# A change to a kernel

A Trainium2 kernel in raw Bass. Each change is traced through the code before it is run; then its result is given, and at the end why.

## The inputs

From the reference program:

~~~python
kernel_name = 'mk_seq_preln_d1_jaxref_r8_72e79f'
~~~

The reference program's inputs, by name, type and shape:

~~~text
L0_attn_x: float32 [2, 1024, 128]
L0_attn_W_attn: float32 [128, 384]
L0_attn_b_attn: float32 [384]
L0_attn_W_proj: float32 [128, 128]
L0_attn_b_proj: float32 [128]
L0_ffn_Wg: float32 [8, 128]
L0_ffn_W1: float32 [8, 512, 128]
L0_ffn_b1: float32 [8, 512]
L0_ffn_Wo: float32 [128, 256]
L0_ffn_bo: float32 [128]
~~~

## The kernel

This version passes the check below. Parts that the changes do not touch are left out, as marked.

~~~python
import concourse.bass as bass
from concourse import mybir
from contextlib import ExitStack
F32 = mybir.dt.float32
F32R = mybir.dt.float32r
BF16 = mybir.dt.bfloat16
U32 = mybir.dt.uint32
ALU = mybir.AluOpType
ACT = mybir.ActivationFunctionType
AX = mybir.AxisListType
P = 128
B, T, C = 2, 1024, 128
H, DH = 16, 8
WIN, POOLED, LEVELS = 64, 8, 4
NB = T // WIN
GH = 4
NG = H // GH
UNITS = B * NG
LK = LEVELS * POOLED
TT = T // P
SLOTS = 3
SR = SLOTS * GH * DH
E, HID = 8, 256
TOPK = 2
LN_EPS, GATE_EPS = 1e-5, 1e-9
QSCALE = 1.0 / float(DH) ** 0.5
MASKED = -1.0e30
PAD = WIN
C_IDENT = 0
C_BAND = C_IDENT + P
C_PADMASK = C_BAND + WIN
C_POOLW = C_PADMASK + NB * LK
C_DEN = C_POOLW + 1
# ... lines 34 to 41 stand in the diff
    c = np.zeros((P, C_COLS), np.float32)
# ... lines 43 to 50 left out
    for j in range(GH):
        c[j * LK:(j + 1) * LK, C_DEN + j * DH:C_DEN + (j + 1) * DH] = weight[:LK, None]
# ... lines 53 to 59 stand in the diff
    return c
GENERAL = {"bias", "xT", "qk", "kp", "v", "pv", "guard", "shiftT", "proj", "w1", "w2", "x2T", "gatelog", "hidT", "y"}
ACT_LAST = {"v", "hidT"}
# ... lines 63 to 123 stand in the diff
GEN = [s for s in SCHEDULE if s[0] in GENERAL]
# ... lines 125 to 127 left out
HID_BANKS = 5
# ... lines 129 to 134 stand in the diff
        def sb(name, shape, dt=F32):
            return ctx.enter_context(nc.sbuf_tensor(name, shape, dt))
        def sem(name):
            return ctx.enter_context(nc.semaphore(name))
        const = sb("const", [P, C_COLS])
# ... lines 140 to 146 stand in the diff
        bv_lo = sb("bv_lo", [2, C])
# ... lines 148 to 160 stand in the diff
        bproj_b = sb("bproj_b", [P, C])
        bo_b = sb("bo_b", [P, C])
        xT_hi = sb("xT_hi", [P, PAD + T], F32R)
        xT_lo = sb("xT_lo", [P, PAD + T], F32R)
        pool_sum = [sb(f"pool_sum{l}", [P, T // (POOLED << l)]) for l in range(LEVELS)]
        xpool = sb("xpool", [P, NB, LEVELS, POOLED])
        xpool_hi = sb("xpool_hi", [P, NB, LK], F32R)
        xpool_lo = sb("xpool_lo", [P, NB, LK], F32R)
        arena = sb("arena", [P, 4, T], F32R)
        q_hi, q_lo, k_hi, k_lo = (arena[:, n, :] for n in range(4))
        kpool = sb("kpool", [P, NB * LK])
        kpool_hi = sb("kpool_hi", [P, NB * LK], F32R)
        kpool_lo = sb("kpool_lo", [P, NB * LK], F32R)
        vwin = sb("vwin", [P, NB, C])
        vpool = sb("vpool", [P, NB, NG, WIN])
        qst = [sb(f"qst{i}", [P, T], F32R) for i in range(2)]
        qmk = [sb(f"qmk{i}", [P, GH, T], F32R) for i in range(2)]
        kst = [sb(f"kst{i}", [P, PAD + T], F32R) for i in range(2)]
        pks = sb("pks", [SR, NB * LK], F32R)
        pkm = [sb(f"pkm{i}", [P, NB, GH, LK], F32R) for i in range(2)]
# ... lines 181 to 189 left out
        mv = sb("mv", [P, TT, 2])
# ... lines 191 to 197 stand in the diff
        wo_raw = sb("wo_raw", [P, HID])
# ... lines 199 to 203 left out
        x2T = [(xT_hi, xT_lo), (kst[0], kst[1])]
# ... lines 205 to 218 left out
        yout = [sb(f"yout{i}", [P, C]) for i in range(2)]
# ... lines 220 to 229 stand in the diff
        gen_hi = sem("gen_hi")
        gen_dve = sem("gen_dve")
        gen_act = sem("gen_act")
        veps_ready, rstd_ready, xn_ready, ln2_ready = sem("veps_ready"), sem("rstd_ready"), sem("xn_ready"), sem("ln2_ready")
        xb_ready = sem("xb_ready")
        pool_ready, shift_ready = sem("pool_ready"), sem("shift_ready")
# ... lines 236 to 241 left out
        score_full, exp_done, out_done, norm_done, vaug_ready = (sem(n) for n in ("score_full", "exp_done", "out_done", "norm_done", "vaug_ready"))
        w1_fixed = sem("w1_fixed")
# ... lines 244 to 247 left out
        def wait_gen_done(eng, step):
            kind = step[0] in ACT_LAST
            n = sum((s[0] in ACT_LAST) == kind for s in GEN[:GEN_AT[step] + 1])
            eng.wait_ge(gen_act if kind else gen_dve, n)
        def wait_gen_full(eng, step):
            eng.wait_ge(gen_full, GEN_AT[step] + 1)
# ... lines 254 to 260 left out
        @block.sync
# ... lines 262 to 270 stand in the diff
            sp.dma_start(wo_raw[:, :], wo_d).then_inc(late_in, 16)
# ... lines 272 to 282 stand in the diff
                    sp.wait_ge(score_full, (u - 2) * SPU + 2)
                for n, src in enumerate((q_hi, q_hi, q_lo)):
# ... lines 285 to 290 stand in the diff
                for j in range(GH):
                    move(pkm[s][j:SR:GH, :, j, :], pks[j:SR:GH, :].rearrange("p (c k) -> p c k", k=LK)).then_inc(pkm_in[s], 16)
            def load_local(u):
                g, s = u % NG, u % 2
                rows = slice(g * GH * DH, (g + 1) * GH * DH)
                if u >= 2:
                    sp.wait_ge(score_full, (u - 1) * SPU)
                for n, src in enumerate((k_hi, k_lo, k_hi)):
                    move(kst[s][n * 32:(n + 1) * 32, PAD:], src[rows, :]).then_inc(kst_in[s], 16)
                wait_unit_loads(sp, u, QST)
                for j in range(GH):
                    move(qmk[s][j:SR:GH, j, :], qst[s][j:SR:GH, :]).then_inc(qmk_in[s], 16)
            def load_shift(u):
                s = u % 2
                wait_gen_done(sp, ("shiftT", u))
                for n, src in enumerate((nshift_hi, nshift_lo)):
                    move(qmk[s][SR + n:SR + n + 1, :, :].rearrange("p j (i q) -> p (j i) q", q=P), src[:, :])\
# ... lines 308 to 328 stand in the diff
            for i in range(2):
                sp.wait_ge(out_sent[i], 16 * B * TT // 2)
        @block.gpsimd
        def _(gp):
            steps = [0]
            def then(ins):
                steps[0] += 1
                ins.then_inc(pool_step, 1)
                gp.wait_ge(pool_step, steps[0])
            then(gp.memset(nhalf[:, :], -0.5))
            def rstd_of(n, cols):
# ... lines 340 to 346 stand in the diff
            def values_of(hu):
# ... lines 348 to 354 stand in the diff
                half = NB // 2
                for j in range(GH):
# ... lines 357 to 391 stand in the diff
            for step in SCHEDULE:
                if step[0] == "norm":
# ... lines 394 to 412 stand in the diff
                    gp.wait_ge(hid_done, t * E + e + 1)
                    if e > 1:
                        gp.wait_ge(acc_done, adds)
                    adds += 1
                    gp.tensor_tensor(gacc[t % 2][:, :], gacc[t % 2][:, :], gtmp[(adds - 1) % TMP_RING][:, :], ALU.add).then_inc(acc_done, 1)
        @block.scalar
        def _(act):
# ... lines 420 to 424 left out
            for step in SCHEDULE:
                kind = step[0]
                if kind == "xT":
# ... lines 428 to 438 stand in the diff
                    act.activation(arena[:, 2 * t, 512 * n:512 * (n + 1)], gen_bank(step)[:, :], ACT.Identity,
                                   bias=bias_col[:, t:t + 1]).then_inc(gen_hi, 1)
                elif kind == "v":
                    _, b, n = step
# ... lines 443 to 450 stand in the diff
                    act.activation(w1T_hi[:, n, :], gen_bank(step)[:, :], ACT.Copy).then_inc(gen_hi, 1)
                elif kind == "x2T":
                    _, b, n = step
                    wait_gen_full(act, step)
                    act.activation(x2T[b][0][:, PAD + 512 * n:PAD + 512 * (n + 1)], gen_bank(step)[:, :], ACT.Copy).then_inc(gen_hi, 1)
                elif kind == "score":
# ... lines 457 to 463 left out
                    else:
                        if lo >= P_RING:
                            act.wait_ge(out_done, lo - P_RING + 1)
                        act.activation(prob[lo % P_RING][:, :, :, :],
# ... lines 468 to 473 stand in the diff
                elif kind == "hidden":
                    act.wait_ge(hid_full, hn + 1)
                    if hn == 0:
                        act.wait_ge(out_done, 8 * UNITS)
# ... lines 478 to 489 left out
        def _(dve):
            steps = [0]
            def then(ins):
# ... lines 493 to 547 stand in the diff
                if kind in GENERAL and kind not in ACT_LAST:
                    bk = gen_bank(step)
                    (wait_gen_hi if kind in ACT_FIRST else wait_gen_full)(dve, step)
# ... lines 551 to 567 stand in the diff
                        pair = pool_sum[l - 1][:, :].rearrange("p (a two) -> p a two", two=2)
                        then(dve.tensor_tensor(pool_sum[l][:, :], pair[:, :, 0], pair[:, :, 1], ALU.add))
# ... lines 570 to 579 stand in the diff
                                      xpool_hi[:, :, :].bitcast(F32), ALU.subtract).then_inc(pool_ready, 1)
                elif kind == "qk":
                    _, b, t, n = step
                    cols = slice(512 * n, 512 * (n + 1))
                    dve.scalar_tensor_tensor(arena[:, 2 * t + 1, cols], bk[:, :], bias_col[:, t:t + 1],
                                             arena[:, 2 * t, cols].bitcast(F32), ALU.add, ALU.subtract).then_inc(gen_dve, 1)
                elif kind == "kp":
                    b = step[1]
                    if b:
                        dve.wait_ge(pks_in, 48 * NG)
                    then(dve.scalar_tensor_tensor(kpool[:, :], bk[:, :], bias_col[:, 1:2], const[:, C_PADMASK:C_PADMASK + NB * LK],
                                                  ALU.add, ALU.mult))
# ... lines 592 to 605 stand in the diff
                    if u and m == 0:
# ... lines 607 to 621 left out
                elif kind == "shiftT":
                    u = step[1]
                    if u:
# ... lines 625 to 641 stand in the diff
                    dve.wait_ge(xb_ready, b + 1)
                    dve.tensor_tensor(xres[:, tiles, :], xres[:, tiles, :], bk[:, :].rearrange("p (t c) -> p t c", t=4), ALU.add)\
                       .then_inc(gen_dve, 1)
# ... lines 645 to 651 stand in the diff
                    dve.tensor_copy(woT[:, :, :], bk[:, 0:HID].rearrange("p (a c) -> p a c", a=2))
                    then(dve.tensor_copy(wgT[:, :], bk[:, HID:HID + E]))
                    then(dve.tensor_copy(wgT_hi[:, :], wgT[:, :]))
                    dve.tensor_tensor(wgT_lo[:, :], wgT[:, :], wgT_hi[:, :].bitcast(F32), ALU.subtract).then_inc(gen_dve, 1)
# ... lines 656 to 710 left out
        def _(pe):
            def split3(out, lhs, rhs, start=True, stop=True):
                pe.matmul(out, lhs[0], rhs[0], start=start, stop=False)
# ... lines 714 to 720 stand in the diff
                if kind in GENERAL:
                    bk = gen_bank(step)
                    n = GEN_AT[step]
# ... lines 724 to 740 stand in the diff
                    pe.wait_ge(pool_ready, step[1] + 1)
# ... lines 742 to 763 stand in the diff
                    for i in range(2):
# ... lines 765 to 767 left out
                elif kind == "shiftT":
                    pe.wait_ge(shift_ready, step[1] + 1)
# ... lines 770 to 776 stand in the diff
                        ins = pe.matmul(bk[:, i * C:(i + 1) * C], attT[:, t * P:(t + 1) * P], wproj[:, :], start=True, stop=True)
                elif kind == "w1":
                    pe.wait_ge(w1_fixed, step[1] + 1)
                    if step[1] == 0:
# ... lines 781 to 789 stand in the diff
                elif kind == "x2T":
                    _, b, n = step
                    pe.wait_ge(ln2_ready, 2 * b + n + 1)
# ... lines 793 to 834 left out
                elif kind == "out":
# ... lines 836 to 839 left out
                    if k % 4 == 0:
                        pe.wait_ge(vaug_ready, hu + 1)
# ... lines 842 to 848 stand in the diff
                        for j in range(GH):
                            pe.matmul(o, vaug[hu % 2][:, c % 8, j, :], prob[lo % P_RING][:, i, j, :], start=(j == 0), stop=False)
                        ins = pe.matmul(o, vpool[:, c, u % NG, :], probp[u % 2][:, c, :], start=False, stop=True)
                    ins.then_inc(out_done, 1)
# ... lines 853 to 873 left out
def kernel(**inputs):
# ... lines 875 to 879 left out
    for name in _INS:
        a = np.ascontiguousarray(inputs[name])
        arrays[name] = a
        args.append(nc.dram_tensor(name, a.shape, mybir.dt.from_np(a.dtype), kind="ExternalInput").ap())
    arrays["shape_constants"] = shape_constants(np)
    args.append(nc.dram_tensor("shape_constants", (P, C_COLS), F32, kind="ExternalInput").ap())
    args.append(nc.dram_tensor("out", (B, T, C), F32, kind="ExternalOutput").ap())
# ... lines 887 to 889 left out
~~~

## The check

Each version is built for the chip and then run in the instruction-level simulator with its race detector on. The run must end, and the outputs must be finite and agree with the reference within bounds. A version can fail by a data race, a semaphore race, a deadlock, NaN or inf, wrong values, a read of memory that it has not written, or a refusal by the build. The simulator fills memory that was never written with NaN and refuses most reads of bytes that still belong to an earlier tile.

## Change 1, to the kernel above

~~~diff
--- before.py
+++ after.py
@@ -34,8 +34,7 @@
 C_IOTA = C_DEN + GH * DH
 C_NONPAD = C_IOTA + E
 C_ONES = C_NONPAD + NB * LK
-C_FIRST = C_ONES + P
-C_SEL = C_FIRST + P
+C_SEL = C_ONES + P
 C_HEAD = C_SEL + 2
 C_COLS = C_HEAD + GH
 def shape_constants(np):
@@ -53,7 +52,6 @@
     c[:, C_IOTA:C_IOTA + E] = np.arange(E)
     c[0:2, C_NONPAD:C_NONPAD + NB * LK] = real
     c[0:2, C_ONES:C_ONES + P] = 1.0
-    c[0:2, C_FIRST + WIN:C_FIRST + P] = 1.0
     c[0, C_SEL], c[1, C_SEL + 1] = 1.0, 1.0
     for r in range(2 * GH):
         c[SR + r, C_HEAD + r % GH] = 1.0
@@ -63,61 +61,65 @@
 ACT_FIRST = {"xT", "qk", "w1", "x2T"}
 SPU = 2 + NB // 2
 def schedule():
-    s = [("bias",), ("ln1", 0), ("xT", 0, 0), ("xT", 0, 1), ("pool", 0)]
-    s += [("qk", 0, t, n) for t in range(2) for n in range(2)] + [("kp", 0), ("ln1", 1)]
-    s += [("v", 0, n) for n in range(4)] + [("pv", 0, n) for n in range(4)]
+    s = [("stat", 0, 0), ("weights",), ("apply", 0, 0), ("stat", 0, 1), ("xT", 0, 0), ("apply", 0, 1), ("bias",), ("xT", 0, 1)]
+    s += [("qk", 0, t, n) for t in range(2) for n in range(2)] + [("pool", 0), ("constants",), ("kp", 0)]
+    s += [("v", 0, 0), ("v", 0, 1), ("pv", 0)]
     s += [("guard", 0, m) for m in range(4)] + [("shift", 0), ("shiftT", 0)]
-    local = []
+    local, norms = [], []
+    def attend():
+        u, k = local.pop(0)
+        s.append(("out", u, k))
+        if k % 4 == 1 and norms:
+            s.append(norms.pop(0))
+        if k % 4 == 3:
+            norms.append(("norm", u, k // 4))
     for u in range(UNITS):
-        last_b0 = u == NG - 1
-        prep1 = [("xT", 1, 0), ("xT", 1, 1), ("pool", 1)] + [("qk", 1, t, n) for t in range(2) for n in range(2)] + [("kp", 1)]
+        last_b0, last = u == NG - 1, u == UNITS - 1
         for i in range(SPU):
             s.append(("score", u, i))
             if i >= 2:
                 local.append((u, i - 2))
             if len(local) > 2:
-                s.append(("out",) + local.pop(0))
-                if s[-1][2] % 4 == 3:
-                    s.append(("norm", s[-1][1], s[-1][2] // 4))
+                attend()
+            if u == 0:
+                s += {0: [("stat", 1, 0)], 1: [("apply", 1, 0)], 2: [("stat", 1, 1)], 3: [("apply", 1, 1)]}.get(i, [])
             if last_b0:
-                if i < 5:
-                    s += {0: prep1[0:2], 1: prep1[2:4], 2: prep1[4:5], 3: prep1[5:7], 4: prep1[7:8]}[i]
-            elif u + 1 < UNITS:
-                if 1 <= i <= 4:
-                    s.append(("guard", u + 1, i - 1))
-                if i == 4:
+                s += {0: [("xT", 1, 0), ("xT", 1, 1)], 1: [("qk", 1, 0, 0), ("qk", 1, 0, 1)], 2: [("qk", 1, 1, 0)],
+                      3: [("qk", 1, 1, 1), ("pool", 1)], 4: [("kp", 1)], 8: [("v", 1, 0)], 9: [("v", 1, 1)]}.get(i, [])
+            elif not last:
+                first = 4 if u == 0 else 1
+                if first <= i < first + 4:
+                    s.append(("guard", u + 1, i - first))
+                if i == first + 3:
                     s.append(("shift", u + 1))
-                if i == 6:
+                if i == first + 5:
                     s.append(("shiftT", u + 1))
-            if u == NG and i == 5:
-                s += [("ln2", 0, 0), ("ln2", 0, 1)]
-            if u == NG and i in (7, 8):
-                s.append(("x2T", 0, i - 7))
-            if u == UNITS - 2 and i == 8:
+            if u == NG:
+                s += {5: [("ln2", 0, 0)], 6: [("ln2", 0, 1)], 7: [("x2T", 0, 0)], 8: [("x2T", 0, 1)]}.get(i, [])
+            if u == NG + 1 and i == 8:
                 s.append(("w2",))
-            if u == UNITS - 1:
-                s += {1: [("gatelog", 0)], 2: [("gate", 0)]}.get(i, [])
-                if i >= 2:
-                    s.append(("w1", i - 2))
-        if last_b0 or u == UNITS - 1:
+            if u == NG + 2:
+                s += {7: [("gatelog", 0)], 8: [("gate", 0)]}.get(i, [])
+            if last and i >= 1:
+                s += [("w1", i - 1)] if i < E else [("w1", E - 1)] if i == E else []
+        if last_b0 or last:
             while local:
-                s.append(("out",) + local.pop(0))
-                if s[-1][2] % 4 == 3:
-                    s.append(("norm", s[-1][1], s[-1][2] // 4))
+                attend()
+            s += norms
+            norms.clear()
+            s += [("div", u // NG, 0), ("div", u // NG, 1)]
         if last_b0:
-            s += [("guard", u + 1, m) for m in range(4)] + [("shift", u + 1)]
-            s += [("v", 1, n) for n in range(4)] + [("shiftT", u + 1)] + [("pv", 1, n) for n in range(4)]
-            s += [("proj", 0, 0), ("proj", 0, 1)]
-    s += [("proj", 1, 0), ("proj", 1, 1)]
-    extra = {(0, 0): [("ln2", 1, 0)], (0, 2): [("ln2", 1, 1)], (1, 4): [("x2T", 1, 0)], (1, 6): [("x2T", 1, 1)],
-             (2, 1): [("gatelog", 1)], (2, 3): [("gate", 1)]}
+            s += [("guard", u + 1, m) for m in range(4)] + [("shift", u + 1), ("pv", 1)]
+            s += [("shiftT", u + 1), ("proj", 0, 0), ("proj", 0, 1)]
+    extra = {(0, 4): [("proj", 1, 0)], (0, 5): [("proj", 1, 1)], (1, 0): [("ln2", 1, 0)], (1, 2): [("ln2", 1, 1)],
+             (1, 5): [("x2T", 1, 0)], (2, 0): [("x2T", 1, 1)], (2, 2): [("gatelog", 1)], (2, 4): [("gate", 1)]}
     for t in range(B * TT):
         for e in range(E):
             s.append(("hidden", t, e))
             s += extra.get((t, e), [])
-            if t and e == 2:
+            if t and e == 3:
                 s.append(("hidT", t - 1))
-            if t and e == 4:
+            if t and e == 5:
                 s.append(("y", t - 1))
     return s + [("hidT", B * TT - 1), ("y", B * TT - 1)]
 SCHEDULE = schedule()
@@ -129,6 +131,7 @@
 P_RING = 4
 SIG_RING = 3
 TMP_RING = 4
+STAGES = 4
 def build(nc, x_d, wattn_d, battn_d, wproj_d, bproj_d, wg_d, w1_d, b1_d, wo_d, bo_d, const_d, out_d):
     ctx = ExitStack()
     with ctx:
@@ -140,7 +143,7 @@
         ident = const[:, C_IDENT:C_IDENT + P]
         ident_bf = sb("ident_bf", [P, P], BF16)
         band_bf = sb("band_bf", [P, WIN], BF16)
-        rows2 = sb("rows2", [2, NB * LK + 2 * P], F32R)
+        rows2 = sb("rows2", [2, NB * LK + P], F32R)
         bv2 = sb("bv2", [2, C], F32R)
         bv_raw = sb("bv_raw", [2, C])
         bv_hi = sb("bv_hi", [2, C], F32R)
@@ -148,13 +151,13 @@
         xres = sb("xres", [P, B * TT, C])
         xnorm = sb("xnorm", [P, B * TT, C])
         attT = sb("attT", [P, T])
-        rden = sb("rden", [P, 4 * P])
+        denom = sb("denom", [P, T])
         wattn = attT[:, 0:3 * C]
         wqkv = attT[:, 3 * C:6 * C]
         wqkv_hi = sb("wqkv_hi", [P, 3 * C], F32R)
         wqkv_lo = sb("wqkv_lo", [P, 3 * C], F32R)
-        bias_row = rden[0:1, 0:3 * C]
-        b1_rows = rden[0:4 * E, 3 * C:4 * C]
+        bias_row = denom[0:1, 0:3 * C]
+        b1_rows = denom[0:4 * E, 3 * C:4 * C]
         bias_perm = attT[0:1, 6 * C:8 * C]
         bias_col = sb("bias_col", [P, 2])
         wproj = sb("wproj", [P, C])
@@ -191,7 +194,8 @@
         veps = sb("veps", [P, TT])
         rstd = sb("rstd", [P, TT])
         nhalf = sb("nhalf", [P, TT])
-        w1_stage = [xpool[:, :, :, :].rearrange("p (t a) l k -> p t (a l k)", t=4), kpool[:, :].rearrange("p (t c) -> p t c", t=4)]
+        w1_stage = [xpool[:, :, :, :].rearrange("p (t a) l k -> p t (a l k)", t=4), kpool[:, :].rearrange("p (t c) -> p t c", t=4),
+                    xnorm[:, 0:4, :], xnorm[:, 4:8, :]]
         b1_col = sb("b1_col", [P, 4 * E])
         w1T_hi = qmk[0][:, :, :].rearrange("p a (b n) -> p (a b) n", b=2)
         w1T_lo = arena[:, :, :].rearrange("p a (b n) -> p (a b) n", b=2)
@@ -220,10 +224,12 @@
         bank = [ctx.enter_context(nc.psum_tensor(f"bank{i}", [P, 512], F32)) for i in range(8)]
         def gen_bank(step):
             return bank[5 + GEN_AT[step] % GEN_BANKS]
-        x_in = [sem(f"x_in{b}") for b in range(B)]
+        x_in = [sem(f"x_in{b}") for b in range(3)]
         const_in, wattn_in, late_in = sem("const_in"), sem("wattn_in"), sem("late_in")
-        w1_in = [sem(f"w1_in{i}") for i in range(2)]
+        w1_in = [sem(f"w1_in{i}") for i in range(STAGES)]
         cst_ready = sem("cst_ready")
+        xt_ready = sem("xt_ready")
+        div_done = sem("div_done")
         zero_ready = sem("zero_ready")
         wqkv_ready = sem("wqkv_ready")
         gen_full = sem("gen_full")
@@ -262,9 +268,9 @@
         def _(sp):
             xv = x_d.rearrange("b (t p) c -> b p t c", p=P)
             sp.dma_start(xres[:, 0:TT // 2, :], xv[0, :, 0:TT // 2, :]).then_inc(x_in[0], 16)
-            sp.dma_start(xres[:, TT // 2:TT, :], xv[0, :, TT // 2:TT, :]).then_inc(x_in[0], 16)
             sp.dma_start(const[:, :], const_d).then_inc(const_in, 16)
-            sp.dma_start(xres[:, TT:2 * TT, :], xv[1]).then_inc(x_in[1], 16)
+            sp.dma_start(xres[:, TT // 2:TT, :], xv[0, :, TT // 2:TT, :]).then_inc(x_in[1], 16)
+            sp.dma_start(xres[:, TT:2 * TT, :], xv[1]).then_inc(x_in[2], 16)
             sp.dma_start(wproj[:, :], wproj_d).then_inc(late_in, 16)
             sp.dma_start(bproj_b[:, :], bproj_d.partition_broadcast(P)).then_inc(late_in, 16)
             sp.dma_start(bo_b[:, :], bo_d.partition_broadcast(P)).then_inc(late_in, 16)
@@ -272,11 +278,12 @@
             sp.dma_start(wg_raw[:, :], wg_d).then_inc(late_in, 16)
             def move(dst, src):
                 return sp.dma_start(dst.bitcast(F32), src.bitcast(F32))
+            def load_w1(n):
+                sp.dma_start(w1_stage[n % STAGES], w1_d[n].rearrange("(t p) c -> p t c", p=P)).then_inc(w1_in[n % STAGES], 16)
             def load_stacks(u):
                 b, g, s = u // NG, u % NG, u % 2
                 rows = slice(g * GH * DH, (g + 1) * GH * DH)
-                wait_gen_done(sp, ("qk", b, 1, 1))
-                wait_gen_done(sp, ("kp", b))
+                wait_gen_done(sp, ("qk", b, 0, 1))
                 if u < 2:
                     sp.wait_ge(zero_ready, 1 + u)
                 else:
@@ -285,6 +292,7 @@
                     move(qst[s][n * 32:(n + 1) * 32, :], src[rows, :]).then_inc(qst_in[s], 16)
                 if u:
                     wait_unit_loads(sp, u - 1, PKM)
+                wait_gen_done(sp, ("kp", b))
                 for n, src in enumerate((kpool_hi, kpool_lo, kpool_hi)):
                     move(pks[n * 32:(n + 1) * 32, :], src[rows, :]).then_inc(pks_in, 16)
                 sp.wait_ge(pks_in, 48 * (u + 1))
@@ -308,21 +316,27 @@
                       .then_inc(shift_in[s], 16)
                     move(qst[s][SR + n * GH:SR + (n + 1) * GH, :].rearrange("p (i q) -> p i q", q=P), src[:, :])\
                       .then_inc(shift_in[s], 16)
-            load_stacks(0)
             for u in range(UNITS):
-                load_local(u)
-                if u + 1 < UNITS and u + 1 != NG:
-                    load_stacks(u + 1)
-                load_shift(u)
-                if u + 1 == NG:
-                    load_stacks(u + 1)
+                if u % NG == 0:
+                    load_stacks(u)
+                    load_local(u)
+                if (u + 1) % NG:
+                    if u:
+                        load_stacks(u + 1)
+                    load_shift(u)
+                    if u == 0:
+                        load_stacks(u + 1)
+                    load_local(u + 1)
+                else:
+                    load_shift(u)
                 if u == NG:
-                    wait_gen_full(sp, ("pv", 1, 3))
-                    for i in range(2):
-                        sp.dma_start(w1_stage[i], w1_d[i].rearrange("(t p) c -> p t c", p=P)).then_inc(w1_in[i], 16)
-            for n in range(2, E):
-                wait_gen_done(sp, ("w1", n - 2))
-                sp.dma_start(w1_stage[n % 2], w1_d[n].rearrange("(t p) c -> p t c", p=P)).then_inc(w1_in[n % 2], 16)
+                    wait_gen_full(sp, ("pv", 1))
+                    wait_gen_full(sp, ("x2T", 0, 1))
+                    for i in range(STAGES):
+                        load_w1(i)
+            for n in range(STAGES, E):
+                wait_gen_done(sp, ("w1", n - STAGES))
+                load_w1(n)
             for t in range(B * TT):
                 wait_gen_done(sp, ("y", t))
                 sp.dma_start(out_d[t // TT, (t % TT) * P:(t % TT + 1) * P, :], yout[t % 2][:, :]).then_inc(out_sent[t % 2], 16)
@@ -340,7 +354,7 @@
                 gp.wait_ge(veps_ready, n)
                 gp.tensor_tensor(rstd[:, cols], veps[:, cols], nhalf[:, cols], ALU.pow).then_inc(rstd_ready, 1)
             def add_bproj(b):
-                gp.wait_ge(xn_ready, b + 1)
+                gp.wait_ge(xn_ready, 2 * (b + 1))
                 gp.wait_ge(late_in, 80)
                 gp.tensor_tensor(xres[:, b * TT:(b + 1) * TT, :], xres[:, b * TT:(b + 1) * TT, :],
                                  bproj_b[:, :].unsqueeze(1).broadcast_to([P, TT, C]), ALU.add).then_inc(xb_ready, 1)
@@ -348,7 +362,7 @@
                 u, h = hu // 2, hu % 2
                 b, g = u // NG, u % NG
                 if hu == 0 or hu == UNITS:
-                    for n in range(4):
+                    for n in range(2):
                         wait_gen_done(gp, ("v", b, n))
                 if hu >= 2:
                     gp.wait_ge(out_done, 4 * (hu - 1))
@@ -357,35 +371,38 @@
                     c0 = (g * GH + j) * DH
                     ins = gp.tensor_copy(vaug[hu % 2][:, :, j, j * DH:(j + 1) * DH], vwin[:, h * half:(h + 1) * half, c0:c0 + DH])
                 ins.then_inc(vaug_ready, 1)
-            for i in range(2):
-                gp.memset(kst[i][:, :].bitcast(F32), 0.0)
-                gp.memset(pkm[i][:, :, :, :].bitcast(F32), 0.0)
-                then(gp.memset(qmk[i][:, :, :].bitcast(F32), 0.0))
-                if i == 0:
-                    gp.wait_ge(const_in, 16)
+            def blank_keys(i):
+                then(gp.memset(pkm[i][:, :, :, :].bitcast(F32), 0.0))
+                then(gp.memset(kst[i][:, 0:PAD].bitcast(F32), 0.0))
                 then(gp.memset(kst[i][SR:SR + 2, :].bitcast(F32), 1.0))
                 for j in range(GH):
-                    ins = gp.tensor_copy(pkm[i][SR:SR + 2 * GH, :, j, :],
-                                         const[SR:SR + 2 * GH, C_HEAD + j:C_HEAD + j + 1].unsqueeze(2).broadcast_to([2 * GH, NB, LK]))
-                ins.then_inc(zero_ready, 1)
+                    then(gp.tensor_copy(pkm[i][SR:SR + 2 * GH, :, j, :],
+                                        const[SR:SR + 2 * GH, C_HEAD + j:C_HEAD + j + 1].unsqueeze(2).broadcast_to([2 * GH, NB, LK])))
+            def blank_queries(i):
+                gp.memset(qmk[i][:, :, :].bitcast(F32), 0.0).then_inc(zero_ready, 1)
                 gp.wait_ge(zero_ready, i + 1)
-                if i == 0:
-                    rstd_of(1, slice(0, TT))
-            rstd_of(2, slice(0, TT))
+            gp.wait_ge(const_in, 16)
+            blank_keys(0)
+            rstd_of(1, slice(0, TT // 2))
+            rstd_of(2, slice(0, TT // 2))
+            blank_queries(0)
+            then(gp.memset(vwin[0:WIN, 0, :], 0.0))
             for i in range(2):
                 then(gp.memset(vaug[i][:, :, :, :], 0.0))
                 for j in range(GH):
                     ins = gp.memset(vaug[i][:, :, j, 32 + j * DH:32 + (j + 1) * DH], 1.0)
                 then(ins)
+                if i == 0:
+                    blank_keys(1)
+                    blank_queries(1)
             add_bproj(0)
-            add_bproj(1)
             values_of(0)
             values_of(1)
-            n_ln2 = 0
+            n_ln = 2
             def fix_w1(n):
-                st = w1_stage[n % 2]
+                st = w1_stage[n % STAGES]
                 wait_gen_done(gp, ("bias",))
-                gp.wait_ge(w1_in[n % 2], 16 * (n // 2 + 1))
+                gp.wait_ge(w1_in[n % STAGES], 16 * (n // STAGES + 1))
                 then(gp.tensor_tensor(st[:, :, 0:C - 1], st[:, :, 0:C - 1], st[:, :, C - 1:C].broadcast_to([P, 4, C - 1]), ALU.subtract))
                 gp.tensor_copy(st[:, :, C - 1:C], b1_col[:, 4 * n:4 * n + 4].unsqueeze(2)).then_inc(w1_fixed, 1)
             adds = 0
@@ -394,19 +411,26 @@
                     hu = 2 * step[1] + step[2]
                     if hu + 2 < 2 * UNITS and hu + 2 != UNITS and hu + 2 != UNITS + 1:
                         values_of(hu + 2)
-                elif step == ("v", 1, 3):
+                elif step == ("apply", 1, 1):
+                    n_ln += 1
+                    rstd_of(n_ln, slice(0, TT // 2))
+                    add_bproj(1)
+                elif step == ("apply", 1, 0):
+                    n_ln += 1
+                    rstd_of(n_ln, slice(0, TT // 2))
+                elif step == ("v", 1, 1):
                     values_of(UNITS)
                     values_of(UNITS + 1)
                 elif step[0] == "ln2":
-                    n_ln2 += 1
-                    rstd_of(2 + n_ln2, slice(0, TT // 2))
+                    n_ln += 1
+                    rstd_of(n_ln, slice(0, TT // 2))
                 elif step[0] == "w2":
                     gp.wait_ge(late_in, 80)
                     then(gp.tensor_tensor(wg_raw[:, 0:C - 1], wg_raw[:, 0:C - 1], wg_raw[:, C - 1:C].broadcast_to([E, C - 1]), ALU.subtract))
                     then(gp.memset(wg_raw[:, C - 1:C], 0.0))
-                    fix_w1(0)
-                    fix_w1(1)
-                elif step[0] == "w1" and step[1] >= 2:
+                    for n in range(STAGES):
+                        fix_w1(n)
+                elif step[0] == "w1" and step[1] >= STAGES:
                     fix_w1(step[1])
                 elif step[0] == "hidden" and step[2] > 0:
                     _, t, e = step
@@ -428,11 +452,13 @@
                     _, b, n = step
                     wait_gen_full(act, step)
                     if b:
-                        wait_gen_full(act, ("pv", 0, 3))
+                        wait_gen_full(act, ("pv", 0))
                     act.activation(xT_hi[:, PAD + 512 * n:PAD + 512 * (n + 1)], gen_bank(step)[:, :], ACT.Copy).then_inc(gen_hi, 1)
                 elif kind == "qk":
                     _, b, t, n = step
                     wait_gen_full(act, step)
+                    if b == 0:
+                        wait_gen_done(act, ("bias",))
                     if b:
                         wait_unit_loads(act, NG - 1, QST, KST)
                         wait_unit_loads(act, NG - 2, QST, KST)
@@ -443,8 +469,11 @@
                     wait_gen_full(act, step)
                     if b:
                         act.wait_ge(vaug_ready, UNITS)
-                    act.activation(vwin[:, 4 * n:4 * n + 4, :], gen_bank(step)[:, :].rearrange("p (w c) -> p w c", w=4), ACT.Copy)\
-                       .then_inc(gen_act, 1)
+                    full = gen_bank(step)[:, :].rearrange("p (w c) -> p w c", w=4)
+                    act.activation(vwin[:, 8 * n + 1:8 * n + 8:2, :], full, ACT.Copy)
+                    act.activation(vwin[WIN:P, 8 * n:8 * n + 7:2, :], full[0:WIN], ACT.Copy)
+                    k = 4 if n == 0 else 3
+                    act.activation(vwin[0:WIN, 8 * n + 2:8 * n + 2 * k + 1:2, :], full[WIN:P, 0:k, :], ACT.Copy).then_inc(gen_act, 1)
                 elif kind == "w1":
                     n = step[1]
                     wait_gen_full(act, step)
@@ -468,6 +497,14 @@
                                        bank[sc % SCORE_BANKS][:, :].rearrange("p (c j q) -> p c j q", c=2, j=GH), ACT.Exp).then_inc(exp_done, 1)
                         lo += 1
                     sc += 1
+                elif kind == "norm":
+                    _, u, h = step
+                    hu, rows, cols = 2 * u + h, slice(32 * (u % NG), 32 * (u % NG + 1)), slice(512 * h, 512 * (h + 1))
+                    act.wait_ge(out_done, 4 * (hu + 1))
+                    if u == NG and h == 0:
+                        wait_gen_full(act, ("proj", 0, 1))
+                    act.activation(attT[rows, cols], bank[3 + hu % 2][0:32, :], ACT.Copy)
+                    act.activation(denom[rows, cols], bank[3 + hu % 2][32:64, :], ACT.Copy).then_inc(norm_done, 1)
                 elif kind == "gate":
                     act.wait_ge(gsub_ready, step[1] + 1)
                     act.activation(gexp[:, :, :], gexp[:, :, :], ACT.Exp).then_inc(gexp_ready, 1)
@@ -493,55 +530,53 @@
                 steps[0] += 1
                 ins.then_inc(dve_step, 1)
                 dve.wait_ge(dve_step, steps[0])
-            def layer_norm(tiles, sem_out, last_one):
-                k = len(tiles)
+            def statistics(tiles):
                 if lns[0]:
-                    dve.wait_ge(xn_ready, min(lns[0], B))
-                if lns[0] > B:
-                    dve.wait_ge(ln2_ready, lns[0] - B)
+                    dve.wait_ge(xn_ready, min(lns[0], 2 * B))
+                if lns[0] > 2 * B:
+                    dve.wait_ge(ln2_ready, lns[0] - 2 * B)
                 for i, t in enumerate(tiles):
                     ins = dve.bn_stats(stats[:, i, :], xres[:, t, :])
                 then(ins)
-                for i in range(k):
+                for i in range(len(tiles)):
                     ins = dve.bn_aggr(mv[:, i, :], stats[:, i, :])
                 then(ins)
-                dve.tensor_scalar(veps[:, 0:k], mv[:, 0:k, 1], LN_EPS, None, ALU.add).then_inc(veps_ready, 1)
+                dve.tensor_scalar(veps[:, 0:len(tiles)], mv[:, 0:len(tiles), 1], LN_EPS, None, ALU.add).then_inc(veps_ready, 1)
                 lns[0] += 1
+            def normalise(tiles):
                 dve.wait_ge(rstd_ready, lns[0])
                 for i, t in enumerate(tiles):
                     ins = dve.tensor_scalar(xnorm[:, t, :], xres[:, t, :], mv[:, i, 0:1], rstd[:, i:i + 1], ALU.subtract, ALU.mult)
-                if last_one:
-                    then(ins)
-                    ins = dve.memset(xnorm[:, tiles[0]:tiles[-1] + 1, C - 1:C], 1.0)
-                ins.then_inc(sem_out, 1)
+                return ins
+            def tiles_of(b, n):
+                return range(b * TT + 4 * n, b * TT + 4 * n + 4)
             lns = [0]
-            dve.memset(xT_hi[:, 0:PAD].bitcast(F32), 0.0)
-            dve.memset(xT_lo[:, 0:PAD].bitcast(F32), 0.0)
-            then(dve.memset(xpool[:, :, :, :], 0.0))
-            dve.wait_ge(wattn_in, 64)
             def by_d(ap):
                 return ap.rearrange("p (g j d) -> p g d j", g=NG, j=GH)
             def by_row(ap):
                 return ap.rearrange("p (g d j) -> p g d j", g=NG, j=GH)
-            dve.tensor_scalar(by_row(bias_perm[:, 0:C]), by_d(bias_row[:, 0:C]), QSCALE, None, ALU.mult)
-            dve.tensor_copy(by_row(bias_perm[:, C:2 * C]), by_d(bias_row[:, C:2 * C]))
-            dve.tensor_scalar(by_row(wqkv[:, 0:C]), by_d(wattn[:, 0:C]), QSCALE, None, ALU.mult)
-            dve.tensor_copy(by_row(wqkv[:, C:2 * C]), by_d(wattn[:, C:2 * C]))
-            then(dve.tensor_copy(wqkv[:, 2 * C:3 * C], wattn[:, 2 * C:3 * C]))
-            then(dve.tensor_copy(wqkv_hi[:, :], wqkv[:, :]))
-            dve.tensor_tensor(wqkv_lo[:, :], wqkv[:, :], wqkv_hi[:, :].bitcast(F32), ALU.subtract)
-            dve.wait_ge(const_in, 16)
-            dve.tensor_copy(ident_bf[:, :], ident)
-            dve.tensor_copy(band_bf[:, :], const[:, C_BAND:C_BAND + WIN])
-            dve.tensor_copy(rows2[:, :], const[0:2, C_NONPAD:C_NONPAD + NB * LK + 2 * P])
-            dve.tensor_copy(vpool[:, :, :, 32:64].rearrange("p c g d -> p (c g) d"),
-                            const[:, C_DEN:C_DEN + 32].unsqueeze(1).broadcast_to([P, NB * NG, 32]))
-            dve.memset(vpool[:, :, :, 0:32].rearrange("p c g d -> p (c g) d"), 0.0)
-            then(dve.tensor_copy(bv_hi[:, :], bv_raw[:, :]))
-            then(dve.tensor_tensor(bv_lo[:, :], bv_raw[:, :], bv_hi[:, :].bitcast(F32), ALU.subtract))
-            then(dve.tensor_scalar(bv_lo[:, :], bv_lo[:, :], const[0:2, C_SEL + 1:C_SEL + 2], None, ALU.mult))
-            dve.scalar_tensor_tensor(bv2[:, :], bv_hi[:, :].bitcast(F32), const[0:2, C_SEL:C_SEL + 1], bv_lo[:, :], ALU.mult, ALU.add)\
-               .then_inc(wqkv_ready, 1)
+            def weights():
+                dve.memset(xT_hi[:, 0:PAD].bitcast(F32), 0.0)
+                dve.memset(xT_lo[:, 0:PAD].bitcast(F32), 0.0)
+                dve.wait_ge(wattn_in, 64)
+                dve.tensor_scalar(by_row(bias_perm[:, 0:C]), by_d(bias_row[:, 0:C]), QSCALE, None, ALU.mult)
+                dve.tensor_copy(by_row(bias_perm[:, C:2 * C]), by_d(bias_row[:, C:2 * C]))
+                dve.tensor_scalar(by_row(wqkv[:, 0:C]), by_d(wattn[:, 0:C]), QSCALE, None, ALU.mult)
+                dve.tensor_copy(by_row(wqkv[:, C:2 * C]), by_d(wattn[:, C:2 * C]))
+                then(dve.tensor_copy(wqkv[:, 2 * C:3 * C], wattn[:, 2 * C:3 * C]))
+                then(dve.tensor_copy(wqkv_hi[:, :], wqkv[:, :]))
+                dve.tensor_tensor(wqkv_lo[:, :], wqkv[:, :], wqkv_hi[:, :].bitcast(F32), ALU.subtract).then_inc(wqkv_ready, 1)
+            def constants():
+                dve.wait_ge(const_in, 16)
+                dve.tensor_copy(ident_bf[:, :], ident)
+                dve.tensor_copy(band_bf[:, :], const[:, C_BAND:C_BAND + WIN])
+                dve.tensor_copy(rows2[:, :], const[0:2, C_NONPAD:C_NONPAD + NB * LK + P])
+                then(dve.tensor_copy(bv_hi[:, :], bv_raw[:, :]))
+                then(dve.tensor_tensor(bv_lo[:, :], bv_raw[:, :], bv_hi[:, :].bitcast(F32), ALU.subtract))
+                then(dve.tensor_scalar(bv_lo[:, :], bv_lo[:, :], const[0:2, C_SEL + 1:C_SEL + 2], None, ALU.mult))
+                dve.scalar_tensor_tensor(bv2[:, :], bv_hi[:, :].bitcast(F32), const[0:2, C_SEL:C_SEL + 1], bv_lo[:, :], ALU.mult, ALU.add)\
+                   .then_inc(cst_ready, 1)
+            then(dve.memset(xpool[:, :, :, :], 0.0))
             hn = 0
             for step in SCHEDULE:
                 kind = step[0]
@@ -551,17 +586,24 @@
                 if kind == "bias":
                     dve.tensor_copy(bias_col[:, :], bk[:, 0:2])
                     dve.tensor_copy(b1_col[:, :], bk[:, P:P + 4 * E]).then_inc(gen_dve, 1)
-                elif kind == "ln1":
-                    b = step[1]
-                    dve.wait_ge(x_in[b], 32 if b == 0 else 16)
-                    layer_norm(list(range(b * TT, (b + 1) * TT)), xn_ready, False)
+                elif kind == "weights":
+                    weights()
+                elif kind == "constants":
+                    constants()
+                elif kind == "stat":
+                    _, b, n = step
+                    dve.wait_ge(x_in[n if b == 0 else 2], 16)
+                    statistics(tiles_of(b, n))
+                elif kind == "apply":
+                    normalise(tiles_of(*step[1:])).then_inc(xn_ready, 1)
                 elif kind == "xT":
                     _, b, n = step
                     if b:
                         dve.wait_ge(pool_ready, b)
                     cols = slice(PAD + 512 * n, PAD + 512 * (n + 1))
-                    dve.tensor_reduce(pool_sum[0][:, 64 * n:64 * (n + 1)], bk[:, :].rearrange("p (a k) -> p a k", k=POOLED), AX.X, ALU.add)
-                    dve.tensor_tensor(xT_lo[:, cols], bk[:, :], xT_hi[:, cols].bitcast(F32), ALU.subtract).then_inc(gen_dve, 1)
+                    dve.tensor_tensor(xT_lo[:, cols], bk[:, :], xT_hi[:, cols].bitcast(F32), ALU.subtract).then_inc(xt_ready, 1)
+                    dve.tensor_reduce(pool_sum[0][:, 64 * n:64 * (n + 1)], bk[:, :].rearrange("p (a k) -> p a k", k=POOLED), AX.X, ALU.add)\
+                       .then_inc(gen_dve, 1)
                 elif kind == "pool":
                     wait_gen_done(dve, ("xT", step[1], 1))
                     for l in range(1, LEVELS):
@@ -570,10 +612,10 @@
                     for l in range(LEVELS):
                         rep = 1 << l
                         n = NB // rep - 1
-                        for r in range(rep):
-                            ins = dve.tensor_scalar(xpool[:, rep + r:NB:rep, l, :],
-                                                    pool_sum[l][:, 0:n * POOLED].rearrange("p (a k) -> p a k", k=POOLED),
-                                                    1.0 / (POOLED * rep), None, ALU.mult)
+                        ins = dve.tensor_scalar(xpool[:, rep:NB, l, :].rearrange("p (a r) k -> p a r k", r=rep),
+                                                pool_sum[l][:, 0:n * POOLED].rearrange("p (a k) -> p a k", k=POOLED)
+                                                .unsqueeze(2).broadcast_to([P, n, rep, POOLED]),
+                                                1.0 / (POOLED * rep), None, ALU.mult)
                     then(ins)
                     then(dve.tensor_copy(xpool_hi[:, :, :], xpool[:, :, :, :].rearrange("p c l k -> p c (l k)")))
                     dve.tensor_tensor(xpool_lo[:, :, :], xpool[:, :, :, :].rearrange("p c l k -> p c (l k)"),
@@ -592,14 +634,19 @@
                     then(dve.tensor_copy(kpool_hi[:, :], kpool[:, :]))
                     dve.tensor_tensor(kpool_lo[:, :], kpool[:, :], kpool_hi[:, :].bitcast(F32), ALU.subtract).then_inc(gen_dve, 1)
                 elif kind == "pv":
-                    _, b, n = step
+                    b = step[1]
                     if b:
                         dve.wait_ge(out_done, 8 * NG)
-                    for j in range(GH):
-                        rows = slice(j * LK, (j + 1) * LK)
-                        ins = dve.tensor_scalar(vpool[rows, 4 * n:4 * n + 4, :, j * DH:(j + 1) * DH],
-                                                bk[0:LK, :].rearrange("p (c g x) -> p c g x", c=4, g=NG)[:, :, :, j * DH:(j + 1) * DH],
-                                                const[0:LK, C_POOLW:C_POOLW + 1], None, ALU.mult)
+                    else:
+                        dve.tensor_copy(vpool[:, :, :, 32:64].rearrange("p c g d -> p (c g) d"),
+                                        const[:, C_DEN:C_DEN + 32].unsqueeze(1).broadcast_to([P, NB * NG, 32]))
+                        then(dve.memset(vpool[:, :, :, 0:32].rearrange("p c g d -> p (c g) d"), 0.0))
+                    for ci in range(4):
+                        src = slice(ci * LK, (ci + 1) * LK)
+                        for j in range(GH):
+                            ins = dve.tensor_scalar(vpool[j * LK:(j + 1) * LK, ci:NB:4, :, j * DH:(j + 1) * DH],
+                                                    bk[src, :].rearrange("p (c g x) -> p c g x", c=4, g=NG)[:, :, :, j * DH:(j + 1) * DH],
+                                                    const[src, C_POOLW:C_POOLW + 1], None, ALU.mult)
                     ins.then_inc(gen_dve, 1)
                 elif kind == "guard":
                     _, u, m = step
@@ -625,17 +672,12 @@
                         wait_unit_loads(dve, u - 1, SHIFT)
                     then(dve.tensor_copy(nshift_hi[:, :], bk[0:GH * TT, 0:P]))
                     dve.tensor_tensor(nshift_lo[:, :], bk[0:GH * TT, 0:P], nshift_hi[:, :].bitcast(F32), ALU.subtract).then_inc(gen_dve, 1)
-                elif kind == "norm":
-                    _, u, h = step
-                    hu, g = 2 * u + h, u % NG
-                    ob = bank[3 + hu % 2]
-                    dve.wait_ge(out_done, 4 * (hu + 1))
-                    if hu:
-                        dve.wait_ge(norm_done, hu)
-                    then(dve.reciprocal(rden[0:32, :], ob[32:64, :]))
-                    if u == NG and h == 0:
-                        wait_gen_full(dve, ("proj", 0, 1))
-                    dve.tensor_tensor(attT[32 * g:32 * (g + 1), 512 * h:512 * (h + 1)], ob[0:32, :], rden[0:32, :], ALU.mult).then_inc(norm_done, 1)
+                elif kind == "div":
+                    _, b, h = step
+                    cols = slice(512 * h, 512 * (h + 1))
+                    dve.wait_ge(norm_done, 2 * NG * b + 2 * NG - 1 + h)
+                    then(dve.reciprocal(denom[:, cols], denom[:, cols]))
+                    dve.tensor_tensor(attT[:, cols], attT[:, cols], denom[:, cols], ALU.mult).then_inc(div_done, 1)
                 elif kind == "proj":
                     _, b, n = step
                     tiles = slice(b * TT + 4 * n, b * TT + 4 * n + 4)
@@ -645,7 +687,9 @@
                 elif kind == "ln2":
                     _, b, n = step
                     wait_gen_done(dve, ("proj", b, n))
-                    layer_norm(list(range(b * TT + 4 * n, b * TT + 4 * n + 4)), ln2_ready, True)
+                    statistics(tiles_of(b, n))
+                    then(normalise(tiles_of(b, n)))
+                    dve.memset(xnorm[:, b * TT + 4 * n:b * TT + 4 * n + 4, C - 1:C], 1.0).then_inc(ln2_ready, 1)
                 elif kind == "w1":
                     dve.tensor_tensor(w1T_lo[:, step[1], :], bk[:, :], w1T_hi[:, step[1], :].bitcast(F32), ALU.subtract).then_inc(gen_dve, 1)
                 elif kind == "w2":
@@ -714,7 +758,6 @@
                 pe.matmul(out, lhs[0], rhs[1], start=False, stop=False)
                 return pe.matmul(out, lhs[1], rhs[0], start=False, stop=stop)
             wq, wk, wv = (tuple(w[:, t * C:(t + 1) * C] for w in (wqkv_hi, wqkv_lo)) for t in range(3))
-            pe.wait_ge(wqkv_ready, 1)
             sc = lo = hn = 0
             for step in SCHEDULE:
                 kind = step[0]
@@ -724,17 +767,20 @@
                     if n >= GEN_BANKS:
                         wait_gen_done(pe, GEN[n - GEN_BANKS])
                 if kind == "bias":
+                    pe.wait_ge(wqkv_ready, 1)
                     for t in range(2):
                         ins = pe.matmul(bk[:, t:t + 1], bias_perm[0:1, t * C:(t + 1) * C], const[0:1, C_ONES:C_ONES + 1], start=True, stop=True)
                     ins = pe.transpose(bk[:, P:P + 4 * E], b1_rows, ident[0:4 * E, 0:4 * E])
                 elif kind == "xT":
                     _, b, n = step
-                    pe.wait_ge(xn_ready, b + 1)
+                    pe.wait_ge(xn_ready, 2 * b + n + 1)
+                    if b == n == 0:
+                        pe.wait_ge(const_in, 16)
                     for i in range(4):
                         ins = pe.transpose(bk[:, i * P:(i + 1) * P], xnorm[:, b * TT + 4 * n + i, :], ident)
                 elif kind == "qk":
                     _, b, t, n = step
-                    wait_gen_done(pe, ("xT", b, n))
+                    pe.wait_ge(xt_ready, 2 * b + n + 1)
                     cols = slice(PAD + 512 * n, PAD + 512 * (n + 1))
                     ins = split3(bk[:, :], (wq, wk)[t], (xT_hi[:, cols], xT_lo[:, cols]))
                 elif kind == "kp":
@@ -742,22 +788,20 @@
                     ins = split3(bk[:, :], wk, tuple(x[:, :, :].rearrange("p c k -> p (c k)") for x in (xpool_hi, xpool_lo)))
                 elif kind == "v":
                     _, b, n = step
-                    wait_gen_done(pe, ("xT", b, 1))
+                    pe.wait_ge(cst_ready, 1)
+                    pe.wait_ge(xt_ready, 2 * b + n + 1)
                     for i in range(4):
-                        c = 4 * n + i
-                        rows = slice(c * WIN, c * WIN + P)
+                        t = 4 * n + i
+                        rows = slice(PAD + t * P, PAD + (t + 1) * P)
                         out = bk[:, i * C:(i + 1) * C]
                         split3(out, (xT_hi[:, rows], xT_lo[:, rows]), wv, stop=False)
-                        one = NB * LK + (0 if c else P)
-                        ins = pe.matmul(out, rows2[:, one:one + P], bv2[:, :], start=False, stop=True)
+                        ins = pe.matmul(out, rows2[:, NB * LK:NB * LK + P], bv2[:, :], start=False, stop=True)
                 elif kind == "pv":
-                    _, b, n = step
-                    pe.wait_ge(pool_ready, b + 1)
+                    b = step[1]
                     for i in range(4):
-                        c = 4 * n + i
-                        out = bk[0:LK, i * C:(i + 1) * C]
-                        split3(out, (xpool_hi[:, c, :], xpool_lo[:, c, :]), wv, stop=False)
-                        ins = pe.matmul(out, rows2[:, c * LK:(c + 1) * LK], bv2[:, :], start=False, stop=True)
+                        out = bk[:, i * C:(i + 1) * C]
+                        split3(out, tuple(x[:, 4 * i:4 * i + 4, :].rearrange("p c k -> p (c k)") for x in (xpool_hi, xpool_lo)), wv, stop=False)
+                        ins = pe.matmul(out, rows2[:, 4 * i * LK:4 * (i + 1) * LK], bv2[:, :], start=False, stop=True)
                 elif kind == "guard":
                     _, u, m = step
                     wait_unit_loads(pe, u, QST, PKM)
@@ -770,7 +814,7 @@
                     ins = pe.transpose(bk[0:GH * TT, 0:P], nshift[:, :, :].rearrange("p j i -> p (j i)"), ident)
                 elif kind == "proj":
                     _, b, n = step
-                    pe.wait_ge(norm_done, 2 * NG * (b + 1))
+                    pe.wait_ge(div_done, 2 * b + n + 1)
                     pe.wait_ge(late_in, 80)
                     for i in range(4):
                         t = 4 * n + i
@@ -781,9 +825,9 @@
                         wait_unit_loads(pe, UNITS - 1, QST, KST)
                         wait_unit_loads(pe, UNITS - 2, QST, KST)
                     for i in range(4):
-                        ins = pe.transpose(bk[:, i * P:(i + 1) * P], w1_stage[step[1] % 2][:, i, :], ident)
+                        ins = pe.transpose(bk[:, i * P:(i + 1) * P], w1_stage[step[1] % STAGES][:, i, :], ident)
                 elif kind == "w2":
-                    pe.wait_ge(w1_fixed, 2)
+                    pe.wait_ge(w1_fixed, STAGES)
                     for i in range(2):
                         pe.transpose(bk[:, i * P:(i + 1) * P], wo_raw[:, i * P:(i + 1) * P], ident)
                     ins = pe.transpose(bk[:, HID:HID + E], wg_raw[:, :], ident[0:E, 0:E])
@@ -842,7 +886,7 @@
                         if hu >= 2:
                             pe.wait_ge(norm_done, hu - 1)
                     if k == 0 and u % NG == 0:
-                        wait_gen_done(pe, ("pv", u // NG, 3))
+                        wait_gen_done(pe, ("pv", u // NG))
                     for i in range(2):
                         c = 2 * k + i
                         o = ob[0:64, (c % 8) * WIN:(c % 8 + 1) * WIN]
~~~

### Trace

1. Hunks in order.
- Constants: C_FIRST goes, and its row fill goes.
- `schedule()`: layer norm splits into stat/apply; weights, constants, div are new; v has two steps, pv one; norms trail; v(1,*) move inside unit 3; proj(1,*) move after hidden(0,4) and (0,5).
- STAGES=4; rows2 shrinks; rden [P,512] becomes denom [P,1024]; w1_stage gains two xnorm slices.
- Semaphores x_in[3], w1_in[4], xt_ready, div_done.
- SP: load order. Pool: blanking order, vwin memset, rstd and values placement.
- ACT: three v copies, norm copies. DVE: statistics/normalise, weights(), constants(), 4-D pool write, pv, div. PE: matching waits.

2. Constants. rows2 reads `C_NONPAD : + NB*LK + P`, 512+128 columns, and C_ONES sits exactly at C_NONPAD+512. The ones slice is `NB*LK : NB*LK+P`. The indices agree.

3. Layer norm counts. stat(0,0) makes veps_ready 1, apply(0,0) waits rstd_ready 1 and gives xn_ready 1. stat(0,1) waits xn_ready 1 before mv is rewritten. stat(1,0) has lns 2, stat(1,1) lns 3. First ln2 has lns 4: xn_ready 4; the next waits ln2_ready 1. Pool calls rstd_of(1), (2), then n_ln 3, 4 at apply(1,*), then 5 to 8. `add_bproj(1)` waits xn_ready 4, after the last read of the raw xres half. Could Pool block before rstd_of(3)? It stands in values_of(1), which needs v(0,*), and these precede unit 0 and need only batch 0. No cycle.

4. Start-up. PE xT(0,0) waits xn_ready 1 and const_in, so ident is present. PE bias waits wqkv_ready, raised after `dve.wait_ge(wattn_in, 64)`, which covers bias_row and b1_rows in denom. ACT qk of batch 0 waits bias done before reading bias_col. rows2 and bv2 are covered by cst_ready at v. `kp` on DVE reads const after constants(). pv drops its pool_ready wait, but kp precedes it on PE with that wait.

5. xT. `xt_ready` rises on the subtraction, after ACT wrote hi; gen_dve rises on the later reduce, so the bank is freed only after both. Pool waits xT(b,1). v for half n reads columns PAD+512n onward only, covered by xt_ready 2b+n+1.

6. v copies. Tile t holds windows 2t and 2t+1. n=0: full tiles go to vwin 1,3,5,7; lower halves to rows 64:128 of 0,2,4,6; upper halves to rows 0:64 of 2,4,6,8. n=1: 9..15; 8..14; 10,12,14. Every row is written except rows 0:64 of window 0, zeroed by Pool before values_of(0). For batch 1 nobody overwrites that zero. Old value was also zero (pad plus masked bias).

7. Pool write. Destination index is rep + a·rep + r, a<n, the same set as the strided loop; l=3: n=1, windows 8 to 15. The input repeats with stride 0, three free dims. The same elements result.

8. pv. Block i yields partitions 32·ci+k for window 4i+ci; DVE writes `ci:NB:4`, so i=2, ci=1 goes to window 9. Scalar is `const[src, C_POOLW]` on 128 rows; the fill is in left-out lines, though `weight[:LK]` implies a vector longer than 32. PSUM input plus an SBUF scalar is not a pair of SBUF tensors, so the quadrant hang described in the Trainium skill's VectorE page does not arise. Vpool's fills are closed by `then`.

9. Blanking. kst is now zeroed only in 0:PAD; rows 0:96 come by DMA, rows 96:98 are ones, and rows 98:128 past PAD stay unwritten. Does the local score contract over them? That matmul stands in left-out lines. qst rows 104:128 are never written in any printed line either, which suggests operands cut to used rows. Open, moderately reassuring.

10. SP order. S2 needs score 2, L2 10, S3 12, L3 20, S4 22 and kp(1), S5 32, L5 40. Each is reached without the later load. S2 comes before H1, but asks only two scores of unit 0. The k loads follow the kp wait. w1 loads wait x2T(0,1) full, at unit 4, i=8; later SP loads serve units 5 to 7. No cycle; xnorm[0:8] has been transposed by then.

11. w1. w2 at unit 5 fixes four stages; w1(4) waits w1_in[0] 32, loaded after gen_done w1(0). Steps i=1..8 of unit 7 give w1 0..7. qmk[0] is last used by unit 6.

12. Norm and v(1,*). Unit 3: norm(2,1) at i=5 runs values_of(7), needing out_done 24; v(1,0) at i=8 waits vaug_ready 8. values_of(9) needs out_done 32, which needs only vaug 0..7. PE at hu waits norm_done hu−1; norm(hu−2) is emitted at k=1 of the prior half. Sound.

13. div. b=0: norm_done 7 covers even halves through hu=6, then 8; b=1: 15, 16. `denom` and attT for batch 1 are rewritten only after `wait_gen_full(act, ("proj", 0, 1))`, which follows div_done 2.

14. Banks 3 and 4 at the tail. Formerly proj(1,0), with `norm_done` 16, stood before all hidden steps. Now PE may reach hidden(0,3) and (0,4) first; with HID_BANKS 5 these probably take banks 3 and 4, while ACT norms 14 and 15 still read them. The last printed PE wait is norm_done 14 at hu=15. Whether the hidden branch itself waits on norm_done stands in left-out lines. Without one, this is a data race and a bank collision of the PSUM page; banks 0 to 2 are free since the outs waited on exp.

15. Space: +2048 for denom, −512 rows2, −512 const, net about 1 KiB; the total cannot be formed from printed lines.

16. Weighing. All printed chains close. The riskiest new access is hidden(0,3) writing bank 3 after proj(1,*) moved; only an unseen wait closes it. Second is the unzeroed kst tail. The careful re-threading elsewhere makes a pass somewhat more likely, with a data race as the main alternative.

Verdict before the run: it passes the check (chance of passing: 62 in 100).

### Result

The version passed the check.

## Why change 1 passed

A near version failed with a data race:

~~~text
RaceCondition: Single-core race (core 0)
READ(bias_col) without proper synchronization with prior op WRITE(bias_col) which is DVE instruction #39, but this READ is only synchronized with DVE instructions through #38.
Prior Instruction I-1718 : DVE TensorCopy wait:S[gen_full]>=2 out=[dt.float32@bias_col_set:[[2, 128], [1, 2]]] in=[dt.float32@bank6_set:[[512, 128], [1, 2]]] 
Current Instruction I-871 : ACT Activation wait:S[gen_full]>=4 out=[dt.float32r@arena_set:[[4096, 128], [1, 512]]] in=[dt.float32@bank5_set:[[512, 128], [1, 512]], dt.float32@bias_col_set:[[2, 128], [1, 1]], 1, 0] func=ActivationFunctionType.Identity  update:S[gen_hi]++1
~~~

From that version to this one:

~~~diff
--- before.py
+++ after.py
@@ -458,4 +458,6 @@
                     _, b, t, n = step
                     wait_gen_full(act, step)
+                    if b == 0:
+                        wait_gen_done(act, ("bias",))
                     if b:
                         wait_unit_loads(act, NG - 1, QST, KST)
~~~

The easiest break is the first read of `bias_col` on ACT. `schedule()` now puts `("bias",)` between the two xT steps, so the general steps run xT(0,0), bias, xT(0,1), qk(0,0,0), with indices 0 to 3. PE's qk formerly waited `wait_gen_done(pe, ("xT", b, n))`, and that count included the earlier bias step. It now waits `pe.wait_ge(xt_ready, 2 * b + n + 1)`, which is 1 here and is met by xT(0,0), before DVE's bias copies. The bank wait at index 3 covers only index 0: the message shows index 3 in bank5 and index 1 in bank6. So `gen_full` 4 shows that PE has filled the bias bank, but says nothing about DVE's copy out of it into `bias_col`.

The near version lacks `wait_gen_done(act, ("bias",))`, and its message names exactly this pair: the DVE copy #39 into `bias_col` and the ACT Identity activation behind `gen_full` 4. Coverage through #38 likely comes from PE's xT(0,1) wait on `xn_ready` 2. In this version ACT waits for `gen_dve` 2, raised on the `b1_col` copy that follows the `bias_col` copy on DVE.

The rule comes from the message: a read on another engine needs a wait that covers the write. The architecture page agrees that engines synchronise only through semaphores. Chip behaviour: not run.

The trace in hindsight. The forecast was right. Step 4 decided it with "ACT qk of batch 0 waits bias done before reading bias_col". It did not show why the wait is needed: the bias step moved. The last step named hidden(0,3) on bank 3 as riskiest instead.

Step 3 is false in "it stands in values_of(1), which needs v(0,*)": the v wait is under `hu == 0 or hu == UNITS`, so values_of(0) holds it.

Step 9 (which kst and qst rows are contracted), step 14 (the hidden branch's waits) and step 8 (the C_POOLW fill) rested on left-out lines. The pass settles for the simulator that none of them faults; the protecting lines stay unseen.

To carry over. When a step is moved later and a consumer's wait is narrowed from a whole-step counter to an earlier signal, list every buffer the old counter covered by order alone, and find a wait for each first read on another engine.
